# Compressed interaction network over embedded fields, followed by a dense tower

A Trainium2 kernel in raw Bass, and a series of changes to it. Each change is traced through the code, then its result is given.

The batch runs as 32 chunks of 32 samples; GPSIMD gathers embedding rows into `gathered`, and the sync engine copies them through `x_scratch` into the shifted tiles `xsh` and into `xall`. For each of three interaction layers the vector engine multiplies `xsh` by the layer's input in pairs of tiles, eight for layers 1 and 2 and two plus part of one more tile for layer 0, and the tensor engine contracts the products into `y0`, `y1` or `y2`. A pair of kind W is multiplied whole, while pairs of kind P and D are split into a high part by the scalar engine and a low part by GPSIMD or the vector engine. Rings of four, three and two slots hold the pairs, and counting semaphores `made`, `high`, `low` and `used`, one set per kind, order their writers and readers. After the chunk loop the pooled maps and the dense inputs go through three dense layers, whose weights come from the seven loads in `top`.

## The inputs

The reference program's inputs, by name, type and shape:

~~~text
dense_ctx: float32 [1024, 16]
ids: int32 [1024, 32]
tbl_0: float32 [12500, 16]
tbl_1: float32 [12500, 16]
tbl_2: float32 [12500, 16]
tbl_3: float32 [12500, 16]
tbl_4: float32 [125000, 16]
tbl_5: float32 [1000, 16]
tbl_6: float32 [1000, 16]
tbl_7: float32 [12500, 16]
tbl_8: float32 [125000, 16]
tbl_9: float32 [125000, 16]
tbl_10: float32 [1250, 16]
tbl_11: float32 [1000, 16]
tbl_12: float32 [1250, 16]
tbl_13: float32 [125000, 16]
tbl_14: float32 [1000, 16]
tbl_15: float32 [1000, 16]
tbl_16: float32 [1250, 16]
tbl_17: float32 [1000, 16]
tbl_18: float32 [1000, 16]
tbl_19: float32 [125000, 16]
tbl_20: float32 [1250, 16]
tbl_21: float32 [1250, 16]
tbl_22: float32 [1250, 16]
tbl_23: float32 [1250, 16]
tbl_24: float32 [1000, 16]
tbl_25: float32 [125000, 16]
tbl_26: float32 [1250, 16]
tbl_27: float32 [125000, 16]
tbl_28: float32 [1250, 16]
tbl_29: float32 [1250, 16]
tbl_30: float32 [12500, 16]
tbl_31: float32 [1000, 16]
W_top1: float32 [272, 512]
b_top1: float32 [512]
W_top2: float32 [512, 256]
b_top2: float32 [256]
W_top3: float32 [256, 1]
L0_rec_W0: float32 [128, 1024]
L0_rec_b0: float32 [128]
L0_rec_W1: float32 [128, 2048]
L0_rec_b1: float32 [128]
L0_rec_W2: float32 [128, 2048]
L0_rec_b2: float32 [128]
~~~

## The kernel

This version passes the check below.

~~~python
import concourse.bass as bass
from concourse import mybir
from contextlib import ExitStack
FIELDS = 32
EMBED = 16
BATCH = 1024
MAPS = 128
HALF = MAPS // 2
GROUPS = 4
SAMPLES = 32
CHUNKS = BATCH // SAMPLES
COLS = SAMPLES * EMBED
PER_GROUP = SAMPLES // GROUPS
TILES = FIELDS * HALF // 128
BLOCK = 4
BLOCKS = TILES // BLOCK
PAIR = 2
PAIRS = TILES // PAIR
SHIFTS = [[0, 8, 12, 16], [8, 16, 20, 24], [4, 20, 24, 28], [12, 28, 0, 4]]
MID = BLOCK
MIDQ = FIELDS
MIDN = FIELDS // 2
ROWS = 2 * FIELDS
DENSE = 16
HID1, HID2 = 512, 256
TOP_LOADS = 7
KIND = ["P", "W", "D", "W", "P", "W", "D", "P"]
ORDER = {k: [g for g in range(PAIRS) if KIND[g] == k] for k in "WPD"}
MAKE = [0, 1, 2, 3, 4, ("low", 2), 5, 6, 7, ("low", 6)]
USE = [1, 3, 0, 2, 5, 4, 6, 7]
SPLIT = [g for g in range(PAIRS) if KIND[g] != "W"]
L0_PAIRS = 2
NW, NP, ND = (len(ORDER[k]) for k in "WPD")
WRING, PRING, DRING = 4, 3, 2
W_CHUNK = 2 * NW + L0_PAIRS
assert W_CHUNK % WRING == 0 and 2 * NP % PRING == 0 and 2 * ND % DRING == 0
def shift(k, quarter):
    return SHIFTS[quarter][k // BLOCK] + k % BLOCK
def is_last(c):
    return isinstance(c, int) and c == CHUNKS - 1
def whole0(c, g):
    return g if isinstance(c, int) and c == 0 else L0_PAIRS + W_CHUNK * (c - 1) + NW + g
def number(layer, c, g):
    kind, j = KIND[g], ORDER[KIND[g]].index(g)
    if kind == "W":
        before = 0 if layer == 1 else NW + (0 if is_last(c) else L0_PAIRS)
        return L0_PAIRS + W_CHUNK * c + before + j
    n = NP if kind == "P" else ND
    return 2 * n * c + (layer - 1) * n + j
def slot0(c, g):
    return (g if isinstance(c, int) and c == 0 else L0_PAIRS + NW + g) % WRING
def slot(layer, c, g):
    kind = KIND[g]
    at_zero = number(layer, CHUNKS - 1 if is_last(c) else 0, g)
    return at_zero % {"W": WRING, "P": PRING, "D": DRING}[kind]
def wait(eng, semaphore, count):
    if not (isinstance(count, int) and count < 1):
        eng.wait_ge(semaphore, count)
def dlrm_tower(nc, tables, ids, field_base, dense_t, w0a, w0b, w0ma, w0mb,
               w1_whole, w1_split, w2_whole, w2_split,
               bias0, bias1, bias2, wt1, bt1, wt2, bt2, wt3, out):
    fp32 = mybir.dt.float32
    fp32r = mybir.dt.float32r
    i32 = mybir.dt.int32
    ALU = mybir.AluOpType
    ACT = mybir.ActivationFunctionType
    AX = mybir.AxisListType
    ctx = ExitStack()
    with ctx:
        def sb(name, shape, dt=fp32):
            return ctx.enter_context(nc.sbuf_tensor(name, shape, dt))
        def sem(name):
            return ctx.enter_context(nc.semaphore(name))
        scratch = nc.dram_tensor("x_scratch", [CHUNKS, ROWS, COLS], fp32, kind="Internal")
        ids_sb = sb("ids_sb", [128, CHUNKS * PER_GROUP], i32)
        base_sb = sb("base_sb", [128, 1])
        rows_sb = sb("rows_sb", [128, CHUNKS * PER_GROUP], i32)
        rows_now = [sb(f"rows_now{s}", [128, PER_GROUP], i32) for s in range(2)]
        gathered = [sb(f"gathered{s}", [128, PER_GROUP * EMBED]) for s in range(2)]
        xsh = [sb(f"xsh{s}", [128, TILES, COLS]) for s in range(2)]
        xall = [sb(f"xall{s}", [128, COLS]) for s in range(2)]
        whole = [sb(f"whole{s}", [128, PAIR, COLS]) for s in range(WRING)]
        pfull = sb("pfull", [128, PRING, PAIR, COLS])
        phigh = [sb(f"phigh{s}", [128, PAIR, COLS], fp32r) for s in range(PRING)]
        plow = [sb(f"plow{s}", [128, PAIR, COLS], fp32r) for s in range(PRING)]
        dhigh = [sb(f"dhigh{s}", [128, PAIR, COLS], fp32r) for s in range(DRING)]
        dlow = [sb(f"dlow{s}", [128, PAIR, COLS], fp32r) for s in range(DRING)]
        zmid = sb("zmid", [128, COLS])
        kept01 = [sb(f"kept01{s}", [128, COLS]) for s in range(2)]
        kept2 = [sb(f"kept2{s}", [128, COLS]) for s in range(2)]
        pool01 = sb("pool01", [128, BATCH])
        pool2 = sb("pool2", [128, BATCH])
        w0ma_sb = sb("w0ma_sb", [128, MAPS])
        w0mb_sb = sb("w0mb_sb", [128, MAPS])
        w0 = sb("w0", [128, BLOCK, MAPS])
        w0m = sb("w0m", [128, MAPS])
        ww = {n: sb(f"w{n}_whole", [128, PAIR * NW, MAPS]) for n in (1, 2)}
        wh = {n: sb(f"w{n}_high", [128, PAIR * len(SPLIT), MAPS], fp32r) for n in (1, 2)}
        wl = {n: sb(f"w{n}_low", [128, PAIR * len(SPLIT), MAPS], fp32r) for n in (1, 2)}
        bias = [sb(f"bias{n}_sb", [128, 1]) for n in range(3)]
        wt1_sb = sb("wt1_sb", [128, 2, HID1])
        wt1d_sb = sb("wt1d_sb", [DENSE, HID1])
        dense_sb = sb("dense_sb", [DENSE, BATCH])
        bt1_sb = sb("bt1_sb", [128, HID1 // 128])
        wt2_sb = sb("wt2_sb", [128, HID1 // 128, HID2])
        bt2_sb = sb("bt2_sb", [128, HID2 // 128])
        wt3_sb = sb("wt3_sb", [128, HID2 // 128])
        hid1 = xsh[0][:, 0:HID1 // 128 * 2, :].rearrange("p (m h) n -> p m (h n)", h=2)
        hid2 = xsh[1][:, 0:HID2 // 128 * 2, :].rearrange("p (m h) n -> p m (h n)", h=2)
        flat = pfull[:, :, :, :].rearrange("p s t n -> p (s t n)")
        n_split = PAIR * len(SPLIT) * MAPS
        wraw = {n: flat[:, (n - 1) * n_split:n * n_split].rearrange("p (t m) -> p t m", m=MAPS)
                for n in (1, 2)}
        w0a_sb = whole[2][:, 0, :].rearrange("p (t m) -> p t m", m=MAPS)
        w0b_sb = whole[2][:, 1, :].rearrange("p (t m) -> p t m", m=MAPS)
        y_sb = whole[3][0:1, :, :].rearrange("p t n -> p (t n)")
        banks = ctx.enter_context(nc.psum_tensor("banks", [128, 8, COLS], fp32))
        y0, y1, y2 = (banks[:, n, :] for n in range(3))
        h1, h2 = (banks[:, n, :] for n in range(3, 5))
        xps = banks[:, 5, :]
        dfull = banks[:, 6:8, :]
        ids_loaded = sem("ids_loaded")
        rows_ready = sem("rows_ready")
        rows_staged = sem("rows_staged")
        gather_done = [sem(f"gather_done{s}") for s in range(2)]
        scratch_written = [sem(f"scratch_written{s}") for s in range(2)]
        xall_loaded = [sem(f"xall_loaded{s}") for s in range(2)]
        xsh_loaded = [[sem(f"xsh_loaded{s}_{b}") for b in range(BLOCKS)] for s in range(2)]
        w0_loaded = sem("w0_loaded")
        w12_loaded = sem("w12_loaded")
        bias_loaded = sem("bias_loaded")
        top_loaded = sem("top_loaded")
        w0_ready = sem("w0_ready")
        weights_staged = sem("weights_staged")
        high_weights = sem("high_weights")
        low_weights = sem("low_weights")
        xps_ready = sem("xps_ready")
        made = {k: sem(f"made_{k}") for k in "WPD"}
        high = {k: sem(f"high_{k}") for k in "PD"}
        low = {k: sem(f"low_{k}") for k in "PD"}
        used = {k: sem(f"used_{k}") for k in "WPD"}
        mid_ready = sem("mid_ready")
        y0_ready = sem("y0_ready")
        h1_ready = sem("h1_ready")
        h2_ready = sem("h2_ready")
        kept0_ready = sem("kept0_ready")
        kept1_ready = sem("kept1_ready")
        kept2_ready = sem("kept2_ready")
        pooled01 = sem("pooled01")
        pooled2 = sem("pooled2")
        hid1_psum = sem("hid1_psum")
        hid1_ready = sem("hid1_ready")
        hid2_psum = sem("hid2_psum")
        hid2_ready = sem("hid2_ready")
        y_psum = sem("y_psum")
        y_ready = sem("y_ready")
        y_stored = sem("y_stored")
        def shifted_rows(first, tiles):
            return bass.AP(tensor=scratch, offset=first * COLS,
                           ap=[[ROWS * COLS, CHUNKS], [COLS, FIELDS], [COLS, tiles], [1, COLS]])
        block = ctx.enter_context(nc.Block())
        def out_ready(eng, layer, c):
            g = USE[-1]
            eng.wait_ge(used[KIND[g]], number(layer, c, g) + 1)
        @block.sync
        def _(sp):
            sp.dma_start(ids_sb[:, :], ids).then_inc(ids_loaded, 16)
            sp.dma_start(base_sb[:, :], field_base).then_inc(ids_loaded, 16)
            def feed(c, s, i, first=False):
                sp.wait_ge(gather_done[s], 16 * PER_GROUP * (i + 1))
                for copy in range(2):
                    for j in range(GROUPS):
                        sp.dma_start(
                            scratch[c, copy * FIELDS:(copy + 1) * FIELDS,
                                    j * PER_GROUP * EMBED:(j + 1) * PER_GROUP * EMBED],
                            gathered[s][j * FIELDS:(j + 1) * FIELDS, :],
                        ).then_inc(scratch_written[s], 16)
                sp.wait_ge(scratch_written[s], 16 * 2 * GROUPS * (i + 1))
                for b in range(BLOCKS):
                    if not first:
                        g = b * BLOCK // PAIR + 1
                        sp.wait_ge(made[KIND[g]], number(2, c - 2, g) + 1)
                    for q in range(GROUPS):
                        sp.dma_start(
                            xsh[s][q * FIELDS:(q + 1) * FIELDS, b * BLOCK:(b + 1) * BLOCK, :],
                            shifted_rows(SHIFTS[q][b], BLOCK)[c],
                        ).then_inc(xsh_loaded[s][b], 16)
                    if b == 0:
                        for j in range(GROUPS):
                            sp.dma_start(xall[s][j * FIELDS:(j + 1) * FIELDS, :],
                                         scratch[c, 0:FIELDS, :]).then_inc(xall_loaded[s], 16)
            for s in range(2):
                feed(s, s, 0, first=True)
            with sp.Fori(1, CHUNKS // 2) as i:
                for s in range(2):
                    feed(2 * i + s, s, i)
            sp.wait_ge(y_ready, 2)
            sp.dma_start(out.rearrange("b one -> one b"), y_sb).then_inc(y_stored, 16)
            sp.wait_ge(y_stored, 16)
        @block.gpsimd
        def _(pool):
            def stage_rows(c, s):
                nc.gpsimd.tensor_copy(rows_now[s][:, :], rows_sb[:, bass.ds(c * PER_GROUP, PER_GROUP)]
                                      ).then_inc(rows_staged, 1)
                pool.wait_ge(rows_staged, 1)
                pool.sem_inc(rows_staged, -1)
            def gather(s, n):
                pool.indirect_dma_start(
                    out=gathered[s][:, n * EMBED:(n + 1) * EMBED], out_offset=None,
                    in_=tables,
                    in_offset=bass.IndirectOffsetOnAxis(ap=rows_now[s][:, n:n + 1], axis=0),
                ).then_inc(gather_done[s], 16)
            def take_low(layer, c, g):
                n, k = number(layer, c, g), slot(layer, c, g)
                pool.wait_ge(high["P"], n + 1)
                wait(pool, used["P"], n - PRING + 1)
                nc.gpsimd.tensor_tensor(plow[k][:, :, :], pfull[:, k, :, :], phigh[k][:, :, :],
                                        ALU.subtract).then_inc(low["P"], 1)
            half = PER_GROUP // 2
            share = [half * (j + 1) // NP - half * j // NP for j in range(NP)]
            def free_buffer(s, i):
                pool.wait_ge(scratch_written[s], 16 * 2 * GROUPS * (i + 1))
            def chunk(c, s, i):
                for layer, ahead, first in ((1, 2, half), (2, 3, 0)):
                    gathers = not (isinstance(c, int) and c + ahead >= CHUNKS)
                    to = s if ahead == 2 else 1 - s
                    if gathers and first == 0:
                        free_buffer(to, i + s)
                        stage_rows(c + ahead, to)
                    n = first
                    for j, g in enumerate(ORDER["P"]):
                        take_low(layer, c, g)
                        for _ in range(share[j] if gathers else 0):
                            gather(to, n)
                            n += 1
            pool.wait_ge(rows_ready, 1)
            for s in range(2):
                stage_rows(s, s)
                for n in range(PER_GROUP):
                    gather(s, n)
            free_buffer(0, 0)
            stage_rows(2, 0)
            for n in range(half):
                gather(0, n)
            for s in range(2):
                chunk(s, s, 0)
            with pool.Fori(1, CHUNKS // 2 - 2) as i:
                for s in range(2):
                    chunk(2 * i + s, s, i)
            for c in range(CHUNKS - 4, CHUNKS):
                chunk(c, c % 2, c // 2)
        @block.scalar
        def _(act):
            act.dma_start(w0a_sb, w0a).then_inc(w0_loaded, 16)
            act.dma_start(w0b_sb, w0b).then_inc(w0_loaded, 16)
            act.dma_start(w0ma_sb[MIDQ:MIDQ + MIDN, :], w0ma).then_inc(w0_loaded, 16)
            act.dma_start(w0mb_sb[MIDQ:MIDQ + MIDN, :], w0mb).then_inc(w0_loaded, 16)
            for n, b in enumerate((bias0, bias1, bias2)):
                act.dma_start(bias[n][:, :], b).then_inc(bias_loaded, 16)
            for n, w in ((1, w1_split), (2, w2_split)):
                act.dma_start(wraw[n], w).then_inc(weights_staged, 16)
            for n, w in ((1, w1_whole), (2, w2_whole)):
                act.dma_start(ww[n][:, :, :], w).then_inc(w12_loaded, 16)
            act.wait_ge(weights_staged, 2 * 16)
            for n in (1, 2):
                nc.scalar.copy(wh[n][:, :, :], wraw[n]).then_inc(high_weights, 1)
            top = [(wt1_sb[:, :, :], wt1[0:2 * 128, :].rearrange("(t p) n -> p t n", p=128)),
                   (wt1d_sb[:, :], wt1[2 * 128:2 * 128 + DENSE, :]),
                   (dense_sb[:, :], dense_t), (bt1_sb[:, :], bt1),
                   (wt2_sb[:, :, :], wt2.rearrange("(t p) n -> p t n", p=128)),
                   (bt2_sb[:, :], bt2), (wt3_sb[:, :], wt3)]
            act.wait_ge(bias_loaded, 3 * 16)
            def relu(dst, src, b):
                return nc.scalar.activation(dst, src, ACT.Relu, bias=b)
            def copy_x(c, s, i):
                act.wait_ge(xall_loaded[s], 16 * GROUPS * (i + 1))
                wait(act, mid_ready, c)
                nc.scalar.copy(xps, xall[s][:, :]).then_inc(xps_ready, 1)
            def take_high(layer, c, g):
                kind, n, k = KIND[g], number(layer, c, g), slot(layer, c, g)
                full = pfull[:, k, :, :] if kind == "P" else dfull
                act.wait_ge(made[kind], n + 1)
                wait(act, used[kind], n - (PRING if kind == "P" else DRING) + 1)
                nc.scalar.copy((phigh if kind == "P" else dhigh)[k][:, :, :], full
                               ).then_inc(high[kind], 1)
            def after_layer0(c, s):
                act.wait_ge(y0_ready, c + 1)
                if not (isinstance(c, int) and c == 0):
                    g = PAIRS - 1
                    act.wait_ge(made[KIND[g]], number(1, c - 1, g) + 1)
                relu(h1[0:HALF, :], y0[HALF:MAPS, :], bias[0][HALF:MAPS, :])
                relu(h1[HALF:MAPS, :], y0[HALF:MAPS, :], bias[0][HALF:MAPS, :]).then_inc(h1_ready, 1)
                wait(act, pooled01, c - 1)
                relu(kept01[s][0:HALF, :], y0[0:HALF, :], bias[0][0:HALF, :]).then_inc(kept0_ready, 1)
            def after_layer2(c, s):
                out_ready(act, 2, c)
                wait(act, pooled2, c - 1)
                relu(kept2[s][:, :], y2, bias[2][:, :]).then_inc(kept2_ready, 1)
            def chunk(c, s, i, first=False, last=False):
                for g in SPLIT[:2]:
                    take_high(1, c, g)
                if not first:
                    after_layer2(c - 1, 1 - s)
                if not last:
                    copy_x(c + 1, 1 - s, i + s)
                for g in SPLIT[2:]:
                    take_high(1, c, g)
                out_ready(act, 1, c)
                relu(h2[0:HALF, :], y1[0:HALF, :], bias[1][0:HALF, :])
                relu(h2[HALF:MAPS, :], y1[0:HALF, :], bias[1][0:HALF, :]).then_inc(h2_ready, 1)
                take_high(2, c, SPLIT[0])
                relu(kept01[s][HALF:MAPS, :], y1[HALF:MAPS, :], bias[1][HALF:MAPS, :]
                     ).then_inc(kept1_ready, 1)
                take_high(2, c, SPLIT[1])
                if not last:
                    after_layer0(c + 1, 1 - s)
                for g in SPLIT[2:]:
                    take_high(2, c, g)
            copy_x(0, 0, 0)
            for dst, src in top:
                act.dma_start(dst, src).then_inc(top_loaded, 16)
            after_layer0(0, 0)
            for s in range(2):
                chunk(s, s, 0, first=s == 0)
            with act.Fori(1, CHUNKS // 2 - 1) as i:
                for s in range(2):
                    chunk(2 * i + s, s, i)
            for s in range(2):
                chunk(CHUNKS - 2 + s, s, CHUNKS // 2 - 1, last=s == 1)
            after_layer2(CHUNKS - 1, 1)
            act.wait_ge(top_loaded, TOP_LOADS * 16)
            for n in range(2):
                for m in range(HID1 // 128):
                    act.wait_ge(hid1_psum, n * (HID1 // 128) + m + 1)
                    relu(hid1[:, m, n * COLS:(n + 1) * COLS], banks[:, n * 4 + m, :],
                         bt1_sb[:, m:m + 1]).then_inc(hid1_ready, 1)
            for n in range(2):
                for m in range(HID2 // 128):
                    act.wait_ge(hid2_psum, n * (HID2 // 128) + m + 1)
                    relu(hid2[:, m, n * COLS:(n + 1) * COLS], banks[:, n * 2 + m, :],
                         bt2_sb[:, m:m + 1]).then_inc(hid2_ready, 1)
            for n in range(2):
                act.wait_ge(y_psum, n + 1)
                nc.scalar.copy(y_sb[:, n * COLS:(n + 1) * COLS], banks[0:1, 4 + n, :]).then_inc(y_ready, 1)
        @block.vector
        def _(dve):
            dve.wait_ge(ids_loaded, 2 * 16)
            nc.vector.tensor_scalar(rows_sb[:, :], ids_sb[:, :], base_sb[:, 0:1], None,
                                    ALU.add).then_inc(rows_ready, 1)
            dve.wait_ge(w0_loaded, 4 * 16)
            nc.vector.tensor_copy(w0[0:FIELDS, 0, :], w0a_sb[0:FIELDS, 0, :]).then_inc(w0_ready, 1)
            for q in range(1, GROUPS):
                part = slice(q * FIELDS, (q + 1) * FIELDS)
                nc.vector.tensor_tensor(w0[part, 0, :], w0a_sb[part, 0, :], w0b_sb[part, 0, :],
                                        ALU.add).then_inc(w0_ready, 1)
            nc.vector.tensor_tensor(w0[:, 1:BLOCK, :], w0a_sb[:, 1:BLOCK, :], w0b_sb[:, 1:BLOCK, :],
                                    ALU.add).then_inc(w0_ready, 1)
            mid = slice(MIDQ, MIDQ + MIDN)
            nc.vector.tensor_tensor(w0m[mid, :], w0ma_sb[mid, :], w0mb_sb[mid, :],
                                    ALU.add).then_inc(w0_ready, 1)
            for n in (1, 2):
                dve.wait_ge(high_weights, n)
                nc.vector.tensor_tensor(wl[n][:, :, :], wraw[n], wh[n][:, :, :],
                                        ALU.subtract).then_inc(low_weights, 1)
            def twice(t):
                return t.unsqueeze(1).to_broadcast([128, PAIR, COLS])
            def make(layer, c, s, g):
                kind, n, k = KIND[g], number(layer, c, g), slot(layer, c, g)
                if kind == "W":
                    wait(dve, used["W"], n - WRING + 1)
                    dst = whole[k][:, :, :]
                elif kind == "P":
                    wait(dve, low["P"], n - PRING + 1)
                    dst = pfull[:, k, :, :]
                else:
                    wait(dve, low["D"], n)
                    dst = dfull
                nc.vector.tensor_tensor(dst, xsh[s][:, g * PAIR:(g + 1) * PAIR, :],
                                        twice(h1 if layer == 1 else h2), ALU.mult
                                        ).then_inc(made[kind], 1)
            def take_low(layer, c, g):
                n, k = number(layer, c, g), slot(layer, c, g)
                dve.wait_ge(high["D"], n + 1)
                wait(dve, used["D"], n - DRING + 1)
                nc.vector.tensor_tensor(dlow[k][:, :, :], dfull, dhigh[k][:, :, :],
                                        ALU.subtract).then_inc(low["D"], 1)
            def layer0(c, s, i):
                dve.wait_ge(xps_ready, c + 1)
                dve.wait_ge(xsh_loaded[s][0], 16 * GROUPS * (i + 1))
                for g in range(L0_PAIRS):
                    n = whole0(c, g)
                    wait(dve, used["W"], n - WRING + 1)
                    nc.vector.tensor_tensor(whole[slot0(c, g)][:, :, :],
                                            xsh[s][:, g * PAIR:(g + 1) * PAIR, :], twice(xps),
                                            ALU.mult).then_inc(made["W"], 1)
                dve.wait_ge(xsh_loaded[s][MID // BLOCK], 16 * GROUPS * (i + 1))
                wait(dve, y0_ready, c)
                nc.vector.tensor_tensor(zmid[mid, :], xsh[s][mid, MID, :], xps[mid, :],
                                        ALU.mult).then_inc(mid_ready, 1)
            def pool_kept2(c, s):
                dve.wait_ge(kept2_ready, c + 1)
                nc.vector.tensor_reduce(pool2[:, bass.ds(c * SAMPLES, SAMPLES)],
                                        kept2[s][:, :].rearrange("p (b e) -> p b e", e=EMBED),
                                        axis=AX.X, op=ALU.add).then_inc(pooled2, 1)
            def pool_kept01(c, s):
                dve.wait_ge(kept0_ready, c + 1)
                dve.wait_ge(kept1_ready, c + 1)
                nc.vector.tensor_reduce(pool01[:, bass.ds(c * SAMPLES, SAMPLES)],
                                        kept01[s][:, :].rearrange("p (b e) -> p b e", e=EMBED),
                                        axis=AX.X, op=ALU.add).then_inc(pooled01, 1)
            def chunk(c, s, i, first=False, last=False):
                for layer, h_ready in ((1, h1_ready), (2, h2_ready)):
                    dve.wait_ge(h_ready, c + 1)
                    for step in MAKE:
                        if isinstance(step, tuple):
                            take_low(layer, c, step[1])
                            if layer == 1 and step == MAKE[5] and not first:
                                pool_kept2(c - 1, 1 - s)
                            continue
                        if layer == 1 and step % (BLOCK // PAIR) == 0:
                            dve.wait_ge(xsh_loaded[s][step * PAIR // BLOCK], 16 * GROUPS * (i + 1))
                        make(layer, c, s, step)
                    if layer == 1 and not last:
                        layer0(c + 1, 1 - s, i + s)
                pool_kept01(c, s)
            layer0(0, 0, 0)
            for s in range(2):
                chunk(s, s, 0, first=s == 0)
            with dve.Fori(1, CHUNKS // 2 - 1) as i:
                for s in range(2):
                    chunk(2 * i + s, s, i)
            for s in range(2):
                chunk(CHUNKS - 2 + s, s, CHUNKS // 2 - 1, last=s == 1)
            pool_kept2(CHUNKS - 1, 1)
        @block.tensor
        def _(pe):
            def contract(layer, c, y):
                for g in USE:
                    kind, n, k = KIND[g], number(layer, c, g), slot(layer, c, g)
                    start, stop = g == USE[0], g == USE[-1]
                    if kind == "W":
                        pe.wait_ge(made["W"], n + 1)
                        j = ORDER["W"].index(g) * PAIR
                        terms = [(ww[layer][:, j + t, :], whole[k][:, t, :]) for t in range(PAIR)]
                    else:
                        pe.wait_ge(low[kind], n + 1)
                        j = SPLIT.index(g) * PAIR
                        zh, zl = (phigh, plow) if kind == "P" else (dhigh, dlow)
                        terms = []
                        for t in range(PAIR):
                            terms += [(wh[layer][:, j + t, :], zh[k][:, t, :]),
                                      (wh[layer][:, j + t, :], zl[k][:, t, :]),
                                      (wl[layer][:, j + t, :], zh[k][:, t, :])]
                    for m, (w, z) in enumerate(terms):
                        last = nc.tensor.matmul(y, w, z, start=start and m == 0,
                                                stop=stop and m == len(terms) - 1)
                    last.then_inc(used[kind], 1)
            def layer0(c):
                wait(pe, kept0_ready, c)
                for g in range(L0_PAIRS):
                    pe.wait_ge(made["W"], whole0(c, g) + 1)
                    for t in range(PAIR):
                        last = nc.tensor.matmul(y0, w0[:, g * PAIR + t, :], whole[slot0(c, g)][:, t, :],
                                                start=g == 0 and t == 0, stop=False)
                    last.then_inc(used["W"], 1)
                pe.wait_ge(mid_ready, c + 1)
                nc.tensor.matmul(y0, w0m[MIDQ:MIDQ + MIDN, :], zmid[MIDQ:MIDQ + MIDN, :],
                                 start=False, stop=True).then_inc(y0_ready, 1)
            def chunk(c, last=False):
                wait(pe, kept1_ready, c)
                contract(1, c, y1)
                if not last:
                    layer0(c + 1)
                wait(pe, kept2_ready, c)
                contract(2, c, y2)
            pe.wait_ge(w0_ready, GROUPS + 2)
            layer0(0)
            pe.wait_ge(w12_loaded, 2 * 16)
            pe.wait_ge(low_weights, 2)
            for c in range(2):
                chunk(c)
            with pe.Fori(1, CHUNKS // 2 - 1) as i:
                for s in range(2):
                    chunk(2 * i + s)
            for s in range(2):
                chunk(CHUNKS - 2 + s, last=s == 1)
            pe.wait_ge(top_loaded, TOP_LOADS * 16)
            pe.wait_ge(pooled01, CHUNKS)
            pe.wait_ge(pooled2, CHUNKS)
            for n in range(2):
                cols = slice(n * COLS, (n + 1) * COLS)
                for m in range(HID1 // 128):
                    maps = slice(m * 128, (m + 1) * 128)
                    bank = banks[:, n * 4 + m, :]
                    nc.tensor.matmul(bank, wt1_sb[:, 0, maps], pool01[:, cols], start=True, stop=False)
                    nc.tensor.matmul(bank, wt1_sb[:, 1, maps], pool2[:, cols], start=False, stop=False)
                    nc.tensor.matmul(bank, wt1d_sb[:, maps], dense_sb[:, cols],
                                     start=False, stop=True).then_inc(hid1_psum, 1)
            for n in range(2):
                cols = slice(n * COLS, (n + 1) * COLS)
                pe.wait_ge(hid1_ready, (n + 1) * (HID1 // 128))
                for m in range(HID2 // 128):
                    for k in range(HID1 // 128):
                        last = nc.tensor.matmul(banks[:, n * 2 + m, :],
                                                wt2_sb[:, k, m * 128:(m + 1) * 128], hid1[:, k, cols],
                                                start=k == 0, stop=k == HID1 // 128 - 1)
                    last.then_inc(hid2_psum, 1)
            for n in range(2):
                cols = slice(n * COLS, (n + 1) * COLS)
                pe.wait_ge(hid2_ready, (n + 1) * (HID2 // 128))
                for k in range(HID2 // 128):
                    last = nc.tensor.matmul(banks[0:1, 4 + n, :], wt3_sb[:, k:k + 1], hid2[:, k, cols],
                                            start=k == 0, stop=k == HID2 // 128 - 1)
                last.then_inc(y_psum, 1)
def kernel(**inputs):
    import numpy as np
    import concourse.bacc as bacc
    from concourse.bass_utils import run_bass_kernel_spmd
    a = {k: np.asarray(v) for k, v in inputs.items()}
    tables = [a[f"tbl_{f}"] for f in range(FIELDS)]
    first_row = np.cumsum([0] + [t.shape[0] for t in tables[:-1]])
    ids = a["ids"].reshape(CHUNKS, GROUPS, PER_GROUP, FIELDS).transpose(1, 3, 0, 2)
    p = np.arange(128)[:, None]
    shifts = np.array([[shift(k, q) for k in range(TILES)] for q in range(GROUPS)])[p[:, 0] // FIELDS]
    field = (p % FIELDS + shifts) % FIELDS
    w0 = a["L0_rec_W0"].reshape(MAPS, FIELDS, FIELDS)
    own, other = np.broadcast_to(p % FIELDS, (128, BLOCK)), field[:, :BLOCK]
    mid = np.arange(MIDN)
    w1 = a["L0_rec_W1"].reshape(MAPS, FIELDS, HALF)
    w2 = a["L0_rec_W2"].reshape(MAPS, FIELDS, HALF)
    swap = np.r_[HALF:MAPS, 0:HALF]
    w1 = w1[swap][:, field, p % HALF].transpose(1, 2, 0)
    w2 = w2[:, field, p % HALF].transpose(1, 2, 0)
    whole_tiles = [g * PAIR + t for g in ORDER["W"] for t in range(PAIR)]
    split_tiles = [g * PAIR + t for g in SPLIT for t in range(PAIR)]
    arrays = {
        "tables": np.concatenate(tables, axis=0),
        "ids": ids.reshape(128, CHUNKS * PER_GROUP),
        "field_base": np.tile(first_row, GROUPS).astype(np.float32)[:, None],
        "dense_t": a["dense_ctx"].T,
        "w0a": w0[:, own, other].transpose(1, 2, 0),
        "w0b": w0[:, other, own].transpose(1, 2, 0),
        "w0ma": w0[:, mid, mid + MIDN].T,
        "w0mb": w0[:, mid + MIDN, mid].T,
        "w1_whole": w1[:, whole_tiles],
        "w1_split": w1[:, split_tiles],
        "w2_whole": w2[:, whole_tiles],
        "w2_split": w2[:, split_tiles],
        "bias0": a["L0_rec_b0"][:, None],
        "bias1": a["L0_rec_b1"][swap][:, None],
        "bias2": a["L0_rec_b2"][:, None],
        "wt1": a["W_top1"],
        "bt1": a["b_top1"].reshape(HID1 // 128, 128).T,
        "wt2": a["W_top2"],
        "bt2": a["b_top2"].reshape(HID2 // 128, 128).T,
        "wt3": a["W_top3"].reshape(HID2 // 128, 128).T,
    }
    nc = bacc.Bacc("TRN2", target_bir_lowering=False, num_devices=1)
    arrays = {f"in_{k}": np.ascontiguousarray(v) for k, v in arrays.items()}
    args = [nc.dram_tensor(k, v.shape, mybir.dt.from_np(v.dtype), kind="ExternalInput").ap()
            for k, v in arrays.items()]
    args.append(nc.dram_tensor("out_y", (BATCH, 1), mybir.dt.float32, kind="ExternalOutput").ap())
    dlrm_tower(nc, *args)
    return run_bass_kernel_spmd(nc, [arrays], core_ids=[0]).results[0]["out_y"]
~~~

## The check

Each version is built for the chip and then run in the instruction-level simulator with its race detector on. The run must end, and the outputs must be finite and agree with the reference within bounds. A version can fail by a data race (a PSUM bank conflict among them), a semaphore race, a deadlock, NaN or inf, wrong values, a read of memory that it has not written, or a refusal by the build. The simulator fills memory that was never written with NaN and refuses most reads of bytes that still belong to an earlier tile.

## Change 1, to the kernel above

~~~diff
--- before.py
+++ after.py
@@ -159,6 +159,10 @@
             return bass.AP(tensor=scratch, offset=first * COLS,
                            ap=[[ROWS * COLS, CHUNKS], [COLS, FIELDS], [COLS, tiles], [1, COLS]])
         block = ctx.enter_context(nc.Block())
+        def both_copies(j):
+            return bass.AP(tensor=scratch, offset=j * PER_GROUP * EMBED,
+                           ap=[[ROWS * COLS, CHUNKS], [COLS, FIELDS], [FIELDS * COLS, 2],
+                               [1, PER_GROUP * EMBED]])
         def out_ready(eng, layer, c):
             g = USE[-1]
             eng.wait_ge(used[KIND[g]], number(layer, c, g) + 1)
@@ -168,14 +172,13 @@
             sp.dma_start(base_sb[:, :], field_base).then_inc(ids_loaded, 16)
             def feed(c, s, i, first=False):
                 sp.wait_ge(gather_done[s], 16 * PER_GROUP * (i + 1))
-                for copy in range(2):
-                    for j in range(GROUPS):
-                        sp.dma_start(
-                            scratch[c, copy * FIELDS:(copy + 1) * FIELDS,
-                                    j * PER_GROUP * EMBED:(j + 1) * PER_GROUP * EMBED],
-                            gathered[s][j * FIELDS:(j + 1) * FIELDS, :],
-                        ).then_inc(scratch_written[s], 16)
-                sp.wait_ge(scratch_written[s], 16 * 2 * GROUPS * (i + 1))
+                for j in range(GROUPS):
+                    sp.dma_start(
+                        both_copies(j)[c],
+                        gathered[s][j * FIELDS:(j + 1) * FIELDS, :].unsqueeze(1)
+                        .to_broadcast([FIELDS, 2, PER_GROUP * EMBED]),
+                    ).then_inc(scratch_written[s], 16)
+                sp.wait_ge(scratch_written[s], 16 * GROUPS * (i + 1))
                 for b in range(BLOCKS):
                     if not first:
                         g = b * BLOCK // PAIR + 1
@@ -219,7 +222,7 @@
             half = PER_GROUP // 2
             share = [half * (j + 1) // NP - half * j // NP for j in range(NP)]
             def free_buffer(s, i):
-                pool.wait_ge(scratch_written[s], 16 * 2 * GROUPS * (i + 1))
+                pool.wait_ge(scratch_written[s], 16 * GROUPS * (i + 1))
             def chunk(c, s, i):
                 for layer, ahead, first in ((1, 2, half), (2, 3, 0)):
                     gathers = not (isinstance(c, int) and c + ahead >= CHUNKS)
@@ -297,31 +300,32 @@
                 wait(act, pooled2, c - 1)
                 relu(kept2[s][:, :], y2, bias[2][:, :]).then_inc(kept2_ready, 1)
             def chunk(c, s, i, first=False, last=False):
-                for g in SPLIT[:2]:
+                for g in SPLIT[:3]:
                     take_high(1, c, g)
                 if not first:
                     after_layer2(c - 1, 1 - s)
+                take_high(1, c, SPLIT[3])
                 if not last:
                     copy_x(c + 1, 1 - s, i + s)
-                for g in SPLIT[2:]:
-                    take_high(1, c, g)
+                take_high(1, c, SPLIT[4])
                 out_ready(act, 1, c)
                 relu(h2[0:HALF, :], y1[0:HALF, :], bias[1][0:HALF, :])
                 relu(h2[HALF:MAPS, :], y1[0:HALF, :], bias[1][0:HALF, :]).then_inc(h2_ready, 1)
                 take_high(2, c, SPLIT[0])
                 relu(kept01[s][HALF:MAPS, :], y1[HALF:MAPS, :], bias[1][HALF:MAPS, :]
                      ).then_inc(kept1_ready, 1)
-                take_high(2, c, SPLIT[1])
+                for g in SPLIT[1:3]:
+                    take_high(2, c, g)
                 if not last:
                     after_layer0(c + 1, 1 - s)
-                for g in SPLIT[2:]:
+                for g in SPLIT[3:]:
                     take_high(2, c, g)
             copy_x(0, 0, 0)
+            after_layer0(0, 0)
+            for s in range(2):
+                chunk(s, s, 0, first=s == 0)
             for dst, src in top:
                 act.dma_start(dst, src).then_inc(top_loaded, 16)
-            after_layer0(0, 0)
-            for s in range(2):
-                chunk(s, s, 0, first=s == 0)
             with act.Fori(1, CHUNKS // 2 - 1) as i:
                 for s in range(2):
                     chunk(2 * i + s, s, i)
~~~

Each group's two scratch copies become one DMA with a broadcast source, the scalar engine takes some high parts earlier, and the `top` loads follow the first two chunks. Two things are to be checked: whether `both_copies(j)[c]` fills both halves with `scratch_written` thresholds that match its increments, and whether `take_high` before `after_layer2` and `after_layer0` leaves no cycle of waits with the vector engine.

`both_copies(j)[c]` starts at 128j inside chunk c and steps 512 over 32 fields, `FIELDS * COLS` = 16384 over two copies and 1 over 128 columns. It names rows f and f + 32, so four values of `j` fill all 64 rows of 512 columns. Four DMAs add 64 per chunk to `scratch_written[s]`, and `feed` and `free_buffer` both ask for `16 * GROUPS * (i + 1)`, the full count.

In layer 1 the vector engine makes pairs 0 to 4 before `("low", 2)` and `pool_kept2`. The scalar engine takes 0, 2 and 4, whose slots were last read by `contract(2, c - 1, y2)`; that needs `kept2_ready` of only c - 1. Then `after_layer2` releases `pool_kept2`, and 6 and 7 follow as they are made.

In layer 2, pairs 2 and 4 need `h2_ready`, already given, and slots that `out_ready(act, 1, c)` showed used. `after_layer0` needs `y0_ready`, raised before `contract(2, c, y2)`. No circle forms, and the moved `top` loads still add 112.

Verdict: it passes the check.

Result: the version passed the check.

## Change 2, to the kernel above

~~~diff
--- before.py
+++ after.py
@@ -219,7 +219,7 @@
             half = PER_GROUP // 2
             share = [half * (j + 1) // NP - half * j // NP for j in range(NP)]
             def free_buffer(s, i):
-                pool.wait_ge(scratch_written[s], 16 * 2 * GROUPS * (i + 1))
+                pool.wait_ge(scratch_written[s], 16 * GROUPS * (i + 1))
             def chunk(c, s, i):
                 for layer, ahead, first in ((1, 2, half), (2, 3, 0)):
                     gathers = not (isinstance(c, int) and c + ahead >= CHUNKS)
~~~

The GPSIMD wait in `free_buffer` now asks for `16 * GROUPS * (i + 1)` on `scratch_written[s]`, while `feed` keeps its eight increments of 16 per chunk. Two things are to be checked: whether every scratch DMA that reads `gathered[s]` has finished before a gather overwrites it, and whether the gathers that read `rows_now[s]` have finished before `stage_rows` rewrites it.

`feed` issues `2 * GROUPS` = 8 scratch DMAs per chunk, each adding 16, so one chunk raises `scratch_written[s]` by 128. The prologue's `free_buffer(0, 0)` asks for 64 while all eight DMAs of chunk 0 may be in flight. The Trainium skill, "DMA: Bandwidth & Descriptors", states that DMAs in flight on one semaphore fill each other's counts. Any half of the increments can therefore meet 64, and the `gather(0, n)` calls that follow overwrite `gathered[0]` while other copies still read it. This is a semaphore race.

For `rows_now[s]`, the scratch DMAs are issued only once `gather_done[s]` reaches `16 * PER_GROUP * (i + 1)`, so at i = 0 any increment proves that chunk's gathers done. In the GPSIMD trip for chunk 1, `free_buffer(to, i + s)` asks `scratch_written[0]` for 128, which chunk 0 alone supplies. `stage_rows(c + ahead, to)` can then rewrite `rows_now[0]` under the gathers of chunk 2. This second fault lies later in GPSIMD's program, so the prologue wait is met first.

Verdict: it fails with a semaphore race.

Result: the version failed with a semaphore race.

~~~text
SemaphoreRace: Pool (I-406) waits for semaphore $105 scratch_written0 >= 64, which can be met by SP (I-55) (incremented it to 16), SP (I-56) (incremented it to 32), SP (I-57) (incremented it to 48), SP (I-58) (incremented it to 64) and also by SP (I-59) (incremented it to 80), SP (I-60) (incremented it to 96), SP (I-61) (incremented it to 112), SP (I-62) (incremented it to 128): on hardware the wait may pass after either.
~~~

## Change 3, to the kernel above

~~~diff
--- before.py
+++ after.py
@@ -216,39 +216,31 @@
                 wait(pool, used["P"], n - PRING + 1)
                 nc.gpsimd.tensor_tensor(plow[k][:, :, :], pfull[:, k, :, :], phigh[k][:, :, :],
                                         ALU.subtract).then_inc(low["P"], 1)
-            half = PER_GROUP // 2
-            share = [half * (j + 1) // NP - half * j // NP for j in range(NP)]
-            def free_buffer(s, i):
-                pool.wait_ge(scratch_written[s], 16 * 2 * GROUPS * (i + 1))
-            def chunk(c, s, i):
-                for layer, ahead, first in ((1, 2, half), (2, 3, 0)):
-                    gathers = not (isinstance(c, int) and c + ahead >= CHUNKS)
-                    to = s if ahead == 2 else 1 - s
-                    if gathers and first == 0:
-                        free_buffer(to, i + s)
-                        stage_rows(c + ahead, to)
-                    n = first
+            share = [PER_GROUP * (n + 1) // (2 * NP) - PER_GROUP * n // (2 * NP) for n in range(2 * NP)]
+            def chunk(c, s, i, gathers=True):
+                if gathers:
+                    pool.wait_ge(scratch_written[s], 16 * 2 * GROUPS * (i + 1))
+                    stage_rows(c + 2, s)
+                n = 0
+                for layer in (1, 2):
                     for j, g in enumerate(ORDER["P"]):
                         take_low(layer, c, g)
-                        for _ in range(share[j] if gathers else 0):
-                            gather(to, n)
-                            n += 1
+                        if gathers:
+                            for _ in range(share[(layer - 1) * NP + j]):
+                                gather(s, n)
+                                n += 1
             pool.wait_ge(rows_ready, 1)
             for s in range(2):
                 stage_rows(s, s)
                 for n in range(PER_GROUP):
                     gather(s, n)
-            free_buffer(0, 0)
-            stage_rows(2, 0)
-            for n in range(half):
-                gather(0, n)
             for s in range(2):
                 chunk(s, s, 0)
-            with pool.Fori(1, CHUNKS // 2 - 2) as i:
+            with pool.Fori(1, CHUNKS // 2 - 1) as i:
                 for s in range(2):
                     chunk(2 * i + s, s, i)
-            for c in range(CHUNKS - 4, CHUNKS):
-                chunk(c, c % 2, c // 2)
+            for s in range(2):
+                chunk(CHUNKS - 2 + s, s, CHUNKS // 2 - 1, gathers=False)
         @block.scalar
         def _(act):
             act.dma_start(w0a_sb, w0a).then_inc(w0_loaded, 16)
~~~

The GPSIMD engine now stages and gathers chunk `c + 2` entirely within chunk `c`, spreading the gathers over both layers, instead of splitting them between two chunks. Two things are to be checked: whether the `scratch_written[s]` wait at the head of `chunk` frees `gathered[s]` and can always be met, and whether `share` and the loop bounds issue exactly `PER_GROUP` gathers per chunk.

For chunk c = 2i + s the wait asks for `16 * 2 * GROUPS * (i + 1)` = 128(i + 1). `feed` brings `scratch_written[s]` to that count with eight DMAs of 16, the readers of `gathered[s]`. They are issued after `gather_done[s]` counts chunk c's gathers, so `rows_now[s]` is free for `stage_rows(c + 2, s)` as well. Reaching the count takes gathers issued in trip c - 2 and, in the preceding feed, `made` counts from layer 2 of chunk c - 3. GPSIMD issued the low parts behind those in trips before c, so it does not wait on itself.

`share` takes differences of 8n // 6, which are 0, 1, 2, 4, 5, 6, 8. The six shares are 1, 1, 2, 1, 1, 2, in total `PER_GROUP` = 8, and `(layer - 1) * NP + j` runs from 0 to 5. The prologue gathers chunks 0 and 1, the first two trips gather 2 and 3, and `pool.Fori(1, CHUNKS // 2 - 1)` covers trips 2 to 29 and gathers 4 to 31. The last two trips pass `gathers=False`. Each chunk is gathered once, and `gather_done[s]` rises by the 128 that `feed` expects.

Verdict: it passes the check.

Result: the version passed the check.

## Change 4, on top of change 1

~~~diff
--- before.py
+++ after.py
@@ -24,10 +24,10 @@
 DENSE = 16
 HID1, HID2 = 512, 256
 TOP_LOADS = 7
-KIND = ["P", "W", "D", "W", "P", "W", "D", "P"]
+KIND = ["P", "W", "D", "P", "W", "D", "P", "W"]
 ORDER = {k: [g for g in range(PAIRS) if KIND[g] == k] for k in "WPD"}
-MAKE = [0, 1, 2, 3, 4, ("low", 2), 5, 6, 7, ("low", 6)]
-USE = [1, 3, 0, 2, 5, 4, 6, 7]
+MAKE = [0, 1, 2, 3, 4, ("low", 2), 5, 6, 7, ("low", 5)]
+USE = [1, 0, 4, 2, 3, 7, 5, 6]
 SPLIT = [g for g in range(PAIRS) if KIND[g] != "W"]
 L0_PAIRS = 2
 NW, NP, ND = (len(ORDER[k]) for k in "WPD")
~~~

The assignment of pairs to the kinds in `KIND` is permuted, and `MAKE` and `USE` are rewritten to match. Two things are to be checked: whether `MAKE` and `USE` visit the pairs of each kind in the order that `number` assumes for `made` and `used`, and whether the scalar engine's `SPLIT` slices meet `("low", 2)`, `pool_kept2` and `("low", 5)` without a cycle of waits.

`ORDER` becomes P [0, 3, 6], W [1, 4, 7] and D [2, 5], and `number` counts along these lists. `MAKE` makes each kind in that order, and `USE` = 1, 0, 4, 2, 3, 7, 5, 6 does as well. The kinds keep three, three and two pairs, so the rings still divide the counts. The packed weights follow, since `whole_tiles` and `split_tiles` are built from `ORDER["W"]` and `SPLIT`. `USE[-1]` is pair 6, and `out_ready` waits on `used["P"]` for it.

`SPLIT` is [0, 2, 3, 5, 6]. In layer 1 the scalar engine takes 0, 2 and 3, all made before `("low", 2)`, so that step gets its high part. `after_layer2(c - 1, 1 - s)` then raises `kept2_ready` for `pool_kept2`. The vector engine goes on to make 5, 6 and 7, and `take_high` of 5 releases `("low", 5)`.

In layer 2, pairs 0, 2 and 3 come before `after_layer0(c + 1, 1 - s)`. Its `y0_ready` is raised ahead of `contract(2, c, y2)`, and pair 5 follows it. Every wait points back to work already able to finish.

Verdict: it passes the check.

Result: the version passed the check.

## Change 5, on top of change 4

~~~diff
--- before.py
+++ after.py
@@ -300,7 +300,7 @@
                 wait(act, pooled2, c - 1)
                 relu(kept2[s][:, :], y2, bias[2][:, :]).then_inc(kept2_ready, 1)
             def chunk(c, s, i, first=False, last=False):
-                for g in SPLIT[:3]:
+                for g in SPLIT[:2]:
                     take_high(1, c, g)
                 if not first:
                     after_layer2(c - 1, 1 - s)
~~~

The first loop of the scalar engine's `chunk` now runs over `SPLIT[:2]` instead of `SPLIT[:3]`, and the lines after it stay as they were. Two things are to be checked: whether `take_high(1, c, g)` still runs once for every pair in `SPLIT`, so that `high["P"]` reaches each awaited count, and whether `after_layer2(c - 1, 1 - s)` is reached before `pool_kept2` needs `kept2_ready`.

`SPLIT` is [0, 2, 3, 5, 6] and `ORDER["P"]` is [0, 3, 6]. Layer 1 now takes 0 and 2 from `SPLIT[:2]`, then `SPLIT[3]` = 5 and `SPLIT[4]` = 6, so pair 3 is passed over. In chunk 0, pair 0 writes `phigh[0]` and brings `high["P"]` to 1; pair 6, number 2, writes `phigh[2]` and brings it to 2. On GPSIMD, `take_low` of pair 3 has n = 1 and slot 1. Its `pool.wait_ge(high["P"], n + 1)` asks for 2 and passes on pair 6's increment. The subtraction then reads `phigh[1]`, still unwritten.

The order around `after_layer2` holds: it follows the takes of 0 and 2, and pair 2 is what `("low", 2)` needs ahead of `pool_kept2`. Chunk 0 skips both calls under `first`.

The short count is a second fault. `take_low` of pair 6 asks for 3, while the scalar engine stands at `out_ready(act, 1, c)` for `used["P"]` of 3, which needs that low part. GPSIMD reaches pair 3 before pair 6, so the unwritten read is met first.

Verdict: it reads memory that it has not written, or goes out of bounds.

Result: the version read memory that it had not written, or went out of bounds.

~~~text
RuntimeError: Attempt to read data for sbuf tensor phigh1 (id: 23) accessed memory that's uninitialized
~~~

## Change 6, on top of change 4

~~~diff
--- before.py
+++ after.py
@@ -24,10 +24,10 @@
 DENSE = 16
 HID1, HID2 = 512, 256
 TOP_LOADS = 7
-KIND = ["P", "W", "D", "P", "W", "D", "P", "W"]
+KIND = ["P", "W", "P", "W", "D", "P", "W", "D"]
 ORDER = {k: [g for g in range(PAIRS) if KIND[g] == k] for k in "WPD"}
-MAKE = [0, 1, 2, 3, 4, ("low", 2), 5, 6, 7, ("low", 5)]
-USE = [1, 0, 4, 2, 3, 7, 5, 6]
+MAKE = [0, 1, 2, 3, 4, 5, ("low", 4), 6, 7, ("low", 7)]
+USE = [1, 3, 0, 2, 4, 6, 5, 7]
 SPLIT = [g for g in range(PAIRS) if KIND[g] != "W"]
 L0_PAIRS = 2
 NW, NP, ND = (len(ORDER[k]) for k in "WPD")
@@ -300,25 +300,24 @@
                 wait(act, pooled2, c - 1)
                 relu(kept2[s][:, :], y2, bias[2][:, :]).then_inc(kept2_ready, 1)
             def chunk(c, s, i, first=False, last=False):
-                for g in SPLIT[:3]:
+                for g in SPLIT[:2]:
                     take_high(1, c, g)
                 if not first:
                     after_layer2(c - 1, 1 - s)
-                take_high(1, c, SPLIT[3])
                 if not last:
                     copy_x(c + 1, 1 - s, i + s)
-                take_high(1, c, SPLIT[4])
+                for g in SPLIT[2:]:
+                    take_high(1, c, g)
                 out_ready(act, 1, c)
                 relu(h2[0:HALF, :], y1[0:HALF, :], bias[1][0:HALF, :])
                 relu(h2[HALF:MAPS, :], y1[0:HALF, :], bias[1][0:HALF, :]).then_inc(h2_ready, 1)
                 take_high(2, c, SPLIT[0])
                 relu(kept01[s][HALF:MAPS, :], y1[HALF:MAPS, :], bias[1][HALF:MAPS, :]
                      ).then_inc(kept1_ready, 1)
-                for g in SPLIT[1:3]:
-                    take_high(2, c, g)
+                take_high(2, c, SPLIT[1])
                 if not last:
                     after_layer0(c + 1, 1 - s)
-                for g in SPLIT[3:]:
+                for g in SPLIT[2:]:
                     take_high(2, c, g)
             copy_x(0, 0, 0)
             after_layer0(0, 0)
@@ -418,7 +417,7 @@
                     for step in MAKE:
                         if isinstance(step, tuple):
                             take_low(layer, c, step[1])
-                            if layer == 1 and step == MAKE[5] and not first:
+                            if layer == 1 and step == MAKE[6] and not first:
                                 pool_kept2(c - 1, 1 - s)
                             continue
                         if layer == 1 and step % (BLOCK // PAIR) == 0:
~~~

`KIND`, `MAKE` and `USE` are permuted again, the scalar engine's `SPLIT` slices are regrouped, and `pool_kept2` now follows `MAKE[6]`. Two things are to be checked: whether `take_high` of pair 4, issued after `after_layer2` and `copy_x`, can always complete for `("low", 4)`, and whether the `made["D"]` wait on pair 7 in `after_layer0` covers every read of `h1`.

D is now [4, 7]. Ahead of `take_high` of pair 4, `after_layer2(c - 1, 1 - s)` needs `used["D"]` of 4c, the end of `contract(2, c - 1, y2)`. The high parts behind that were taken in the scalar engine's previous trip, and the vector engine ran its D lows before leaving chunk c - 1. `copy_x` needs `mid_ready` of c + 1, raised by `layer0` in chunk c - 1, and `xall_loaded` from the feed of chunk c + 1, whose load waits on pair 1 of layer 2 in chunk c - 1. Meanwhile the vector engine makes 0 to 5 and stops at `("low", 4)`. Pair 4 is made and the scalar engine arrives, with `kept2_ready` already raised, so `pool_kept2` after `MAKE[6]` passes too. In layer 2, `after_layer0` needs `y0_ready`, raised before `contract(2, c, y2)`, so pair 4 follows there as well.

In `after_layer0`, `number(1, c - 1, 7) + 1` is 4(c - 1) + 2, the count pair 7 of layer 1 gives. `MAKE` puts pair 7 after the other seven makes that read `h1`. The Trainium skill, "PSUM — Partial Sum Buffer", states that VectorE's queue is strict FIFO, so all eight reads precede the new `h1`.

Verdict: it passes the check.

Result: the version passed the check.
